# A change to a kernel

A Trainium2 kernel in raw Bass. Each change is traced through the code before it is run; then its result is given, and at the end why.

## The inputs

From the reference program:

~~~python
kernel_name = 'mk_perceiver_d1_seqx_r2_9a9650'
~~~

The reference program's inputs, by name, type and shape:

~~~text
x: float32 [16, 64, 512]
ctx_768: float32 [16, 1601, 384]
L0_xattn_ln1_g: float32 [512]
L0_xattn_ln1_b: float32 [512]
L0_xattn_ln2_g: float32 [384]
L0_xattn_ln2_b: float32 [384]
L0_xattn_Wq: float32 [512, 512]
L0_xattn_bq: float32 [512]
L0_xattn_Wk: float32 [384, 512]
L0_xattn_bk: float32 [512]
L0_xattn_Wv: float32 [384, 512]
L0_xattn_bv: float32 [512]
L0_xattn_Wo: float32 [512, 512]
L0_xattn_bo: float32 [512]
L0_attn_Wq: float32 [512, 512]
L0_attn_bq: float32 [512]
L0_attn_Wk: float32 [512, 512]
L0_attn_bk: float32 [512]
L0_attn_Wv: float32 [512, 512]
L0_attn_bv: float32 [512]
L0_attn_Wo: float32 [512, 512]
L0_attn_bo: float32 [512]
L0_attn_rel_emb: float32 [1023, 32]
L0_ffn_W1: float32 [2048, 512]
L0_ffn_b1: float32 [2048]
L0_ffn_W2: float32 [512, 2048]
L0_ffn_b2: float32 [512]
~~~

## The kernel

This version passes the check below. Parts that the changes do not touch are left out, as marked.

~~~python
from contextlib import ExitStack
import concourse.bass as bass
from concourse import mybir
F32 = mybir.dt.float32
F16 = mybir.dt.float16
BF16 = mybir.dt.bfloat16
ALU = mybir.AluOpType
ACT = mybir.ActivationFunctionType
AX = mybir.AxisListType
P = 128
def build_program(nc, A, out, dump=None):
    B, L, D = A["x"].shape
    _, S, DC = A["ctx_768"].shape
    E = A["L0_xattn_Wq"].shape[1]
    ROWS = B * L
    NT = ROWS // P
    KD, KC, KE = D // P, DC // P, E // P
    FT = S // P
    TAIL = S - FT * P
    NJ = FT + 1
    GROUPS = [range(0, 4), range(4, 9), range(9, NJ)]
    NG = len(GROUPS)
    GROUP_OF = {j: g for g, js in enumerate(GROUPS) for j in js}
    BANKT = 512 // L
    SCALE = float(E) ** -0.5
    EPS = 1e-5
    ctx = ExitStack()
    with ctx:
        def sb(name, shape, dt=F32, stack=ctx):
            return stack.enter_context(nc.sbuf_tensor(name, shape, dt))
        def sem(name):
            return ctx.enter_context(nc.semaphore(name))
        bank = [ctx.enter_context(nc.psum_tensor(f"bank{i}", [P, 512], F32)) for i in range(2)]
# ... lines 34 to 39 stand in the diff
        ones_h = sb("ones_h", [P, P], F16)
        minus_half = sb("minus_half", [P, 16])
        x_sb = sb("x_sb", [P, NT, D])
        VEC = {}
        rows = 0
        for key, n in (("xattn_ln1_g", KD), ("xattn_ln1_b", KD), ("xattn_bq", KE), ("xattn_bk", KE),
                       ("xattn_ln2_g", KC), ("xattn_ln2_b", KC), ("xattn_bv", KE), ("attn_bq", KD),
                       ("attn_bk", KD), ("ffn_b1", A["L0_ffn_b1"].shape[0] // P)):
            VEC[key] = (rows, n)
            rows += n
        NVEC = rows
        vec = sb("vec", [P, NVEC])
        vec_s = sb("vec_s", [P, NVEC])
        def cols(key, c):
            return vec_s[:, VEC[key][0] + c:VEC[key][0] + c + 1]
        def col(key, c):
            return vec[:, VEC[key][0] + c:VEC[key][0] + c + 1]
        yT_all = sb("yT_all", [P, KD, ROWS])
        cT = yT_all[:, 0:KC, :]
        sel_b = sb("sel_b", [P, P], BF16)
        t_vec = sb("t_vec", [P, KE])
        u_const = sb("u_const", [P, KC])
        c_const = sb("c_const", [P, 1])
        sv_vec = sb("sv_vec", [P, KE])
        AREA = 173 * 1024 + 288
        area = sb("area", [P, AREA // 4])
        def carve(at, shape, dt=F32):
            size = 1
            for n in shape[1:]:
                size *= n
            size *= mybir.dt.size(dt)
            assert at % 4 == 0 and at + size <= AREA, (at, size)
            v = area[0:shape[0], at // 4:(at + size + 3) // 4]
            v = v if dt == F32 else v.bitcast(dt)
            if len(shape) > 2:
                letters = "abcde"[:len(shape) - 1]
                v = v.rearrange(f"p ({' '.join(letters)}) -> p {' '.join(letters)}", **{l: n for l, n in zip(letters[1:], shape[2:])})
            return v, at + (size + 3) // 4 * 4
        at = 0
        wq, at = carve(at, [P, KD, E])
        wk, at = carve(at, [P, KC, E])
        wqT, at = carve(at, [P, KE, D])
        wkT, at = carve(at, [P, KE, DC + 1])
        wqk, at = carve(at, [P, KD, DC + 1])
# ... lines 84 to 88 left out
        xwvo, at = carve(at, [P, KC, D])
# ... lines 90 to 94 left out
        xvo_bias, at = carve(at, [P, D])
# ... lines 96 to 98 left out
        H = D // A["L0_attn_rel_emb"].shape[1]
        DH = D // H
        HC = P // DH
        HP = H // 2
        REL = 2 * L
        MAXP = (A["L0_attn_rel_emb"].shape[0] + 1) // 2
        rows16, _ = carve(at, [P, 5, H])
        rel_rows, at = carve(at, [REL, HC, DH])
        relbd, at = carve(at, [P, HC, REL])
        xbo, at = carve(at, [P, D])
        abo, at = carve(at, [P, D])
        fb2, at = carve(at, [P, D])
        small, at = carve(at, [P, 64])
# ... lines 112 to 120 left out
        a_all, at = carve(at, [P, B, NPART * KC + 1, L], BF16)
# ... lines 122 to 137 left out
        mxa, at = carve(at, [P, L])
        mxb, at = carve(at, [P, L])
        mx, at = carve(at, [P, P])
        mq, at = carve(at, [L, 1])
        mbc, at = carve(at, [P, L])
        rz, at = carve(at, [P, L])
        at = 0
        awq, at = carve(at, [P, KD, D])
        awk, at = carve(at, [P, KD, D])
        awv, at = carve(at, [P, KD, D])
        awo, at = carve(at, [P, KD, D])
        assert at <= DENSE_KEPT
        at = DENSE_BIG
        w1T, at = carve(at, [P, KD, F], F16)
        w2T, at = carve(at, [P, KF, D], F16)
        c2T, at = carve(at, [P, KC, P])
        yn, at = carve(at, [P, D])
        yT, at = carve(at, [P, KD, P])
        q2T, at = carve(at, [P, KD, P])
        kbd, at = carve(at, [P, KD, 2, HC, L])
        vbd, at = carve(at, [P, HP, 2, 2, DH])
        anti_f, _ = carve(at, [P, P])
        gs, at = carve(at, [P, H, REL])
        rsk, at = carve(at, [P, H, L])
        early_wraw = [carve(at + i * WPIECE * 4, [P, WPIECE])[0] for i in range(2)]
        ssb, at = carve(at, [P, H, L])
        psb, at = carve(at, [P, H, L])
        ptT, at = carve(at, [P, HP, P])
        ctxT, at = carve(at, [P, KD, P])
        zn, at = carve(at, [P, D])
        zh, at = carve(at, [P, KD, P], F16)
        zl, at = carve(at, [P, KD, P], F16)
        wneg, _ = carve(at, [P, WPIECE], F16)
        wter = [carve(at + (i + 1) * WPIECE * 2, [P, WPIECE], F16)[0] for i in range(3)]
        gf, at = carve(at, [P, KF, P])
        gh, at = carve(at, [P, KF, P], F16)
        gl, at = carve(at, [P, KF, P], F16)
        xb2, at = carve(at, [P, D])
        ot, at = carve(at, [P, D])
        xc, at = carve(at, [P, D])
        zc, at = carve(at, [P, D])
        wraw = [None, None]
        for i in range(2):
            wraw[i], at = carve(at, [P, WPIECE])
        wraw += early_wraw
        def sm(a, n=1):
            return small[:, a:a + n]
        STAT1, MV1, VE1, RS1, STAT2, MV2, VE2, RS2 = 0, 6, 8, 9, 10, 16, 18, 19
        WSUM, WSCALE, WTHR, WNTHR, BMAX, FS, FINV, BEXP = 20, 28, 30, 32, 39, 40, 41, 42
# ... lines 187 to 192 stand in the diff
            xvo_loaded wo_ps wo_out sel_ready raw_tail_zero bn_done aggr_done var_ready negmu_ready rstd_ready nb_ready xn_done hi_ready lo_ready
            tp_ready evac_done score_done max_a max_b max_tail max_all maxT_ready maxq_ready maxbc_ready maxbc_copied
            sub_done exp_done ph_ready pl_ready pv_done rz_ready c_ready out_stored
            dense_loaded rows_loaded abv_loaded zeros_done rel_ps rel_step ab_step wsum_done wthr_ready neg_done ter_done turned_w_ps turned_w
            small_done
            c2_ready o_ps o_taken yT_ps yT_taken q2_ps q2_taken k2_ps k2_taken v2_ps v2_taken
            g_ps g_taken g_stored r_loaded s_ps s_step clip_done radd_done rowmax_done rowsub_done rowexp_done rowsum_done
            inv_step pn_done pt_ps pt_taken ctx_ps ctx_taken ao_ps ao_taken zT_ps zh_taken zT_taken f_ps gelu_done
            gh_ready gl_ready0 gl_ready1 out_ps out_ready x1_step st1 ag1 va1 rs1 y_ready st2 ag2 va2 rs2 z_ready xb_ready
            xb2_ready stored ab2_step""".split()
        s = {n: sem(n) for n in names}
        raw_loaded = [[sem(f"raw_loaded{u}{g}") for g in range(NG)] for u in range(2)]
        x_loaded = [sem(f"x_loaded{h}") for h in range(2)]
        wsum_loaded = [sem(f"wsum_loaded{i}") for i in range(4)]
        wraw_loaded = [sem(f"wraw_loaded{i}") for i in range(4)]
# ... lines 208 to 214 stand in the diff
        OUT_S = OUT_WQT + KE
        OUT_T = OUT_S + KE
        OUT_QK = OUT_T + KD
        OUT_UC = OUT_QK + 1
        OUT_C = OUT_UC + 1
        XVO_TURNED, XVO_ROW = KE, KE + KC + 1
        WO_OUT = KE
        XVO_EARLY = KE + 2
        EXTRA = {0: ("fold", 0, tb[2], ("a_fp32", KC + 1)),
                 2: ("fold", 1, tb[3], ("a_fp32", KC + 1)),
                 4: ("xvo", XVO_EARLY, u_ps, ("wo_out", WO_OUT + XVO_EARLY - 2)),
                 6: ("fold", 2, tb[2], ("a_fp32", NAF + 1)),
                 8: ("xvo", XVO_EARLY + 1, tb[3], ("a_fp32", NAF + 2)),
                 10: ("fold", 3, u_ps, ("wo_out", WO_OUT + XVO_EARLY)),
                 12: ("xvo", XVO_EARLY + 2, tb[2], ("a_fp32", NAF + 3))}
        FBANK = [wr, ww, wr, ww]
        TURN_AT = [{"k": [0], "relative": [1, 2], "values": [3]},
                   {"scores": [4], "xattn_o": [5], "y_turn": [6], "q": [7], "k": [8], "relative": [9], "att_turn": [10, 11],
                    "values": [12], "att_values": [13], "att_o": [14, 15]}]
        W_BUF = [0, 1, 2, 3, 0, 1, 0, 1]
        W_BEFORE = {4: 0, 5: 1, 6: 4, 7: 5}
        NW = 8
        def w_piece(i):
            if i < NW // 2:
                return A["L0_ffn_W1"].rearrange("(c p) e -> p c e", p=P)[:, 4 * i:4 * i + 4, :]
            return A["L0_ffn_W2"].rearrange("(c p) e -> p c e", p=P)[:, i - 4:i - 3, :]
        def before(k, u):
            return (k, 0) if u == 1 else (k - 1, 1)
        def after(k, u):
            return (k, 1) if u == 0 else (k + 1, 0)
        def turned(u, j):
            return bank[(u + j) % 2][:, 0:KC * P].bitcast(F16).rearrange("p (h c k) -> p h c k", h=2, c=KC)
        PV_AT = {j: (2, [j + 5]) for j in range(8)}
        PV_AT |= {9: (1, [0, 1]), 10: (1, [2]), 11: (1, [3]), 12: (1, [4])}
        def back(k, u, d):
            return (k, u) if d == 0 else back(*before(k, u), d - 1)
        def at_least(eng, semaphore, value):
            if not (isinstance(value, int) and value <= 0):
                eng.wait_ge(semaphore, value)
        def wait_alone(eng, semaphore, value):
# ... lines 255 to 257 left out
        def rows(t):
            return slice(t * P, (t + 1) * P) if isinstance(t, int) else bass.ds(t * P, P)
# ... lines 260 to 272 left out
        def _(sp):
            sp.dma_start(wk[:, :, :], A["L0_xattn_Wk"].rearrange("(c p) e -> p c e", p=P)).then_inc(s["wk_loaded"], 16)
            sp.dma_start(wq[:, :, :], A["L0_xattn_Wq"].rearrange("(c p) e -> p c e", p=P)).then_inc(s["wq_loaded"], 16)
            for key, (r, n) in VEC.items():
                sp.dma_start(vec_rows[r:r + n, :], A["L0_" + key].rearrange("(c p) -> c p", p=P)).then_inc(s["vec_loaded"], 16)
            for t in range(NT):
                sp.dma_start(x_sb[:, t, :], A["x"].rearrange("b l d -> (b l) d")[t * P:(t + 1) * P, :]).then_inc(x_loaded[t // (NT // 2)], 16)
            def load_group(n, u, g):
# ... lines 281 to 283 left out
                sp.dma_start(raw[u][:, js[0]:js[-1] + 1, :], full[:, js[0]:js[-1] + 1, :]).then_inc(raw_loaded[u][g], 16)
                if g == NG - 1:
                    tail = ctx_in[n, FT * P:S, :] if isinstance(n, int) else ctx_in[bass.ds(n, 1), FT * P:S, :].squeeze(0)
                    sp.dma_start(raw[u][0:TAIL, FT, :], tail).then_inc(raw_loaded[u][g], 16)
            for g in range(NG):
                load_group(0, 0, g)
            sp.wait_ge(s["prep_ps"], 2 * KE + KD + 4)
            sp.dma_start(xwv, A["L0_xattn_Wv"].rearrange("(c p) e -> p c e", p=P)).then_inc(s["xvo_loaded"], 16)
            sp.dma_start(xwo, A["L0_xattn_Wo"].rearrange("(c p) e -> p c e", p=P)).then_inc(s["xvo_loaded"], 16)
            sp.wait_ge(s["xT_ready"], NT)
            for g in range(NG):
                load_group(1, 1, g)
            def load_a(n, u):
                sp.dma_start(acur[u][:, :, :], a_all[:, n, :, :] if isinstance(n, int) else
                             a_all[:, bass.ds(n, 1), :, :].squeeze(1)).then_inc(acur_loaded[u], 16)
            sp.wait_ge(s["a_part"], NAF)
            load_a(0, 0)
            load_a(1, 1)
            def load_next(k, u, between=None):
                for g in range(NG):
                    wait_alone(sp, s["lo_ready"], NJ * 2 * k + NJ * u + GROUPS[g][-1] + 1)
# ... lines 305 to 307 left out
                wait_alone(sp, s["score_done"], NJ * 2 * k + NJ * (u + 1))
                load_a(2 * k + 2 + u, u)
            def load_for_sum(i):
                if i >= 4:
                    sp.wait_ge(s["wsum_done"], i - 3)
                src = w_piece(i)
                sp.dma_start(wsum_raw[:, i % 4, :].rearrange("p (c e) -> p c e", c=src.shape[1]), src).then_inc(wsum_loaded[i % 4], 16)
            load_next(0, 0)
            load_next(0, 1)
            sp.wait_ge(s["a_part"], 2 * NAF)
            sp.wait_ge(s["wo_ps"], XVO_ROW + 1)
            for i in range(4):
                load_for_sum(i)
            first_rel = MAXP - 1 - L
            for h in range(HC):
                sp.dma_start(rel_rows[:, h, :], A["L0_attn_rel_emb"][first_rel:first_rel + REL, :]).then_inc(s["rows_loaded"], 16)
            for dst, key in ((xbo, "xattn_bo"), (abo, "attn_bo"), (fb2, "ffn_b2")):
                sp.dma_start(dst, A["L0_" + key].partition_broadcast(P)).then_inc(s["rows_loaded"], 16)
            def more_for_sum(g):
                load_for_sum(4 + g)
                if g == NG - 1:
                    load_for_sum(NW - 1)
            load_next(1, 0, more_for_sum)
            load_next(1, 1)
            sp.wait_ge(s["wsum_done"], NW)
            for dst, key in ((awq, "attn_Wq"), (awk, "attn_Wk"), (awv, "attn_Wv"), (awo, "attn_Wo")):
                sp.dma_start(dst, A["L0_" + key].rearrange("(c p) e -> p c e", p=P)).then_inc(s["dense_loaded"], 16)
            with sp.Fori(2, B // 2 - 1) as k:
                load_next(k, 0)
                load_next(k, 1)
            sp.wait_ge(s["c_ready"], B)
            def load_w(i):
                if i in W_BEFORE:
                    sp.wait_ge(s["ter_done"], W_BEFORE[i] + 1)
                src = w_piece(i)
                sp.dma_start(wraw[W_BUF[i]].rearrange("p (c e) -> p c e", c=src.shape[1]), src).then_inc(wraw_loaded[W_BUF[i]], 16)
            for i in range(4):
                load_w(i)
            sp.wait_ge(s["xb_ready"], 1)
            sp.dma_start(abv, A["L0_attn_bv"].partition_broadcast(P)).then_inc(s["abv_loaded"], 16)
            for i in range(4, 6):
# ... lines 349 to 355 stand in the diff
                for v in range(2):
                    src = bass.AP(tensor=skew.tensor, offset=v * L * H * REL + L - 1, ap=[[H * REL - 1, L], [REL, H], [1, L]])
                    sp.dma_start(rsk[v * L:(v + 1) * L, :, :], src).then_inc(s["r_loaded"], 16)
            def store(t):
                wait_alone(sp, s["out_ready"], t + 1)
                sp.dma_start(out_rows[rows(t), :], ot).then_inc(s["stored"], 16)
            def dense(t, c1, c2, c3):
                if c1:
                    skew_store(t)
                    skew_load(t)
                if isinstance(t, int) and t == 0:
                    for i in range(6, NW):
                        load_w(i)
                if c3:
                    store(t - 2)
            run_dense(sp, dense)
            sp.wait_ge(s["stored"], 16 * NT)
        @block.gpsimd
        def _(pool):
            pool.memset(ones_f[:, :], 1.0).then_inc(s["consts_ready"], 1)
            pool.memset(minus_half[:, :], -0.5).then_inc(s["consts_ready"], 1)
            pool.wait_ge(s["consts_ready"], 2)
            pool.affine_select(out=ident_f[:, :], in_=ones_f[:, :], compare_op=ALU.is_equal, fill=0.0, base=0,
                               pattern=[[-1, P]], channel_multiplier=1).then_inc(s["ident_ready"], 1)
            pool.memset(sel_b[:, :], 0.0).then_inc(s["sel_ready"], 1)
            pool.wait_ge(s["sel_ready"], 1)
            for row in (0, 64, 96):
                pool.memset(sel_b[row:row + 1, :], 1.0).then_inc(s["sel_ready"], 1)
            pool.wait_ge(s["sel_ready"], 4)
            for i in range(4):
                sl = slice(NT // 2 * (i % 2), NT // 2 * (i % 2 + 1))
                pool.wait_ge(s["ln_var"], i + 1)
                pool.tensor_tensor(ln_r[:, sl], ln_ve[:, sl], minus_half[:, 0:NT // 2], ALU.pow).then_inc(s["ln_rstd"], 1)
            def rstd(k, u, g):
                n = 2 * k + u
                js = GROUPS[g]
                sl = slice(js[0], js[-1] + 1)
                pool.wait_ge(s["var_ready"], NG * n + g + 1)
                pool.tensor_tensor(rs[u][:, sl], ve[u][:, sl], minus_half[:, 0:len(js)], ALU.pow).then_inc(s["rstd_ready"], 1)
# ... lines 395 to 432 left out
            pool.wait_ge(s["rows_loaded"], 16 * (HC + 3))
# ... lines 434 to 441 left out
            def dense(t, c1, c2, c3):
# ... lines 443 to 446 left out
                if c2:
                    pw(VE2, RS2, t - 1, "va2", "rs2")
                    pool.wait_ge(s["ao_taken"], t)
                    at_least(pool, s["out_ready"], t - 1)
# ... lines 451 to 453 left out
        def _(act):
            act.wait_ge(s["ident_ready"], 1)
            act.copy(ident_h[:, :], ident_f[:, :]).then_inc(s["ident_ready"], 1)
            act.copy(ones_h[:, :], ones_f[:, :]).then_inc(s["ident_ready"], 1)
            act.wait_ge(s["vec_ready"], 2)
            for e in range(KE):
                act.wait_ge(s["prep_ps"], e + 1)
                act.copy(wkT[:, e, 0:DC], tb[e][:, 0:DC]).then_inc(s["prep_out"], 1)
            for e in range(KE):
                act.wait_ge(s["prep_ps"], KE + e + 1)
                act.copy(wqT[:, e, :], tb[e]).then_inc(s["prep_out"], 1)
# ... lines 465 to 470 left out
            for c in range(KD):
                act.wait_ge(s["prep_ps"], 2 * KE + 3 + c)
                act.activation(wqk[:, c, :], tb[c][:, 0:DC + 1], ACT.Identity, bias=0.0, scale=col("xattn_ln1_g", c)).then_inc(s["prep_out"], 1)
            act.wait_ge(s["prep_ps"], 2 * KE + KD + 4)
            act.copy(u_const[:, :], u_ps[:, 8:8 + KC]).then_inc(s["prep_out"], 1)
            act.copy(c_const[:, :], u_ps[:, 16:17]).then_inc(s["prep_out"], 1)
            def rows_out(h):
                for t in range(NT // 2 * h, NT // 2 * (h + 1)):
                    act.wait_ge(s["xT_ready"], t + 1)
                    act.copy(yT_all[:, :, t * P:(t + 1) * P], xb3[t % 3][:, :].rearrange("p (c r) -> p c r", c=KD)).then_inc(s["yT_out"], 1)
            def parts_out(h, part, cs=range(KC + 1)):
                HB = 512 // L
                for c in cs:
                    act.wait_ge(s["a_fp32"], NAF * h + (KC + 1) * part + c + 1)
                    if c < KC:
                        dst = a_all[:, h * HB:(h + 1) * HB, KC * part + c, :]
                        act.copy(dst, a_f[:, c, :].rearrange("p (b l) -> p b l", l=L)).then_inc(s["a_part"], 1)
                    else:
                        r = slice((0, 64, 96)[part], P)
                        act.copy(a_all[r, h * HB:(h + 1) * HB, NPART * KC, :],
                                 a_f[r, c, :].rearrange("p (b l) -> p b l", l=L)).then_inc(s["a_part"], 1)
            def xvo_out(i, src):
# ... lines 493 to 496 left out
                elif i <= XVO_TURNED:
                    act.copy(wvT[:, i - 1, :], src[:, 0:DC]).then_inc(s["wo_out"], 1)
# ... lines 499 to 501 left out
                else:
                    act.copy(xvo_bias, src[:, :]).then_inc(s["wo_out"], 1)
# ... lines 504 to 517 left out
            def high_part(k, u, j):
# ... lines 519 to 521 left out
                at_least(act, s["pv_done"], NJ * (n - 2) + j + 1 if not isinstance(n, int) or n >= 2 else 0)
                act.copy(xh[u][0:m, j, :], raw[u][0:m, j, :]).then_inc(s["hi_ready"], 1)
# ... lines 524 to 527 left out
            def p_high(k, u):
                n = 2 * k + u
                act.wait_ge(s["exp_done"], n + 1)
                act.copy(ph[u][:, :, :], pf[u][:, :, :]).then_inc(s["ph_ready"], 1)
# ... lines 532 to 560 left out
            step(1, 1, extra=3)
            with act.Fori(2, B // 2 - 1) as k:
                step(k, 0)
                step(k, 1)
            step(B // 2 - 1, 0)
            step(B // 2 - 1, 1)
            exps(B // 2 - 1, 1)
            p_high(B // 2 - 1, 1)
            def gelus(t, f4s):
                for f4 in f4s:
                    act.wait_ge(s["f_ps"], 4 * t + f4 + 1)
                    if f4 % 2 == 0:
                        at_least(act, s["gl_ready%d" % (f4 // 2)], t)
                    for f in range(4):
                        act.activation(gf[:, 4 * f4 + f, :], FBANK[f4][:, f * P:(f + 1) * P], ACT.Gelu, bias=col("ffn_b1", 4 * f4 + f),
                                       scale=1.0).then_inc(s["gelu_done"], 1)
            def row_exp(t):
                act.wait_ge(s["rowsub_done"], t + 1)
                act.activation(psb, ssb, ACT.Exp, bias=0.0, scale=1.0).then_inc(s["rowexp_done"], 1)
            def pt_out(t):
                for i in range(2):
                    act.wait_ge(s["pt_ps"], 2 * t + i + 1)
                    at_least(act, s["ctx_ps"], 2 * t)
                    act.copy(ptT[:, 4 * i:4 * i + 4, :].rearrange("p a b -> p (a b)"), gbank[i]).then_inc(s["pt_taken"], 1)
            def yT_out(t):
                act.wait_ge(s["yT_ps"], t + 1)
                at_least(act, s["v2_ps"], t)
                act.copy(yT.rearrange("p a b -> p (a b)"), ws[:, :]).then_inc(s["yT_taken"], 1)
            def q_out(t):
                act.wait_ge(s["q2_ps"], t + 1)
                for m in range(KD):
                    act.activation(q2T[:, m, :], wr[:, m * P:(m + 1) * P], ACT.Identity, bias=col("attn_bq", m), scale=1.0).then_inc(s["q2_taken"], 1)
            def k_out(t):
                if isinstance(t, int) and t == 0:
                    act.wait_ge(s["zeros_done"], 2)
                    act.wait_ge(s["small_done"], 1)
                act.wait_ge(s["k2_ps"], t + 1)
                for m in range(KD):
                    for h in range(HC):
# ... lines 600 to 611 stand in the diff
                act.copy(zh.rearrange("p a b -> p (a b)"), ww[:, :]).then_inc(s["zh_taken"], 1)
            def turned_out(t, place):
                if not isinstance(t, int) or t > 1:
                    return
                for g in TURN_AT[t].get(place, []):
                    act.wait_ge(s["turned_w_ps"], g + 1)
                    i, half = g // 2, g % 2
                    src = u_ps[:, :].bitcast(F16)
                    if i < NW // 2:
                        act.copy(w1T[:, 2 * half:2 * half + 2, 4 * i * P:4 * (i + 1) * P], src.rearrange("p (o f) -> p o f", o=2)).then_inc(s["turned_w"], 1)
                    else:
                        act.copy(w2T[:, 8 * half:8 * half + 8, (i - 4) * P:(i - 3) * P], src.rearrange("p (f o) -> p f o", f=8)).then_inc(s["turned_w"], 1)
            def dense(t, c1, c2, c3):
                turned_out(t, "scores")
                turned_out(t, "xattn_o")
                if c3:
                    z_out(t - 2)
                    gelus(t - 2, range(3))
                if c1:
                    yT_out(t)
                turned_out(t, "y_turn")
                if c3:
                    gelus(t - 2, [3])
                if c2:
                    row_exp(t - 1)
                if c1:
                    q_out(t)
# ... lines 639 to 645 stand in the diff
                for place in ("att_turn", "values", "att_values", "att_o"):
                    turned_out(t, place)
            run_dense(act, dense)
        @block.tensor
        def _(pe):
            pe.wait_ge(s["ident_ready"], 3)
            pe.wait_ge(s["vec_loaded"], 16 * len(VEC))
            pe.transpose(max_ps[:, 0:NVEC], vec_rows[:, :], ident_f[0:NVEC, 0:NVEC]).then_inc(s["vec_T"], 1)
            pe.wait_ge(s["wk_loaded"], 16)
            for e in range(KE):
                for c in range(KC):
                    ins = pe.transpose(tb[e][:, c * P:(c + 1) * P], wk[:, c, e * P:(e + 1) * P], ident_f[:, :])
                ins.then_inc(s["prep_ps"], 1)
            pe.wait_ge(s["wq_loaded"], 16)
            for e in range(KE):
                pe.wait_ge(s["prep_out"], e + 1)
                for c in range(KD):
                    ins = pe.transpose(tb[e][:, c * P:(c + 1) * P], wq[:, c, e * P:(e + 1) * P], ident_f[:, :])
                ins.then_inc(s["prep_ps"], 1)
            pe.wait_ge(s["vec_ready"], 2)
            for n, (w, vec_key, kk) in enumerate(((wk, "xattn_ln2_b", KC), (wq, "xattn_ln1_b", KD))):
                for e in range(KE):
                    for c in range(kk):
                        ins = pe.matmul(u_ps[:, KE * n + e:KE * n + e + 1], w[:, c, e * P:(e + 1) * P], col(vec_key, c),
                                        start=(c == 0), stop=(c == kk - 1))
                ins.then_inc(s["prep_ps"], 1)
            pe.wait_ge(s["prep_out"], OUT_S)
            for c in range(KD):
                for e in range(KE):
                    ins = pe.matmul(tb[c][:, 0:DC + 1], wqT[:, e, c * P:(c + 1) * P], wkT[:, e, :], start=(e == 0), stop=(e == KE - 1))
                ins.then_inc(s["prep_ps"], 1)
            pe.wait_ge(s["prep_out"], OUT_T)
            for m in range(KC):
                for e in range(KE):
                    ins = pe.matmul(u_ps[:, 8 + m:9 + m], wkT[:, e, m * P:(m + 1) * P], t_vec[:, e:e + 1], start=(e == 0), stop=(e == KE - 1))
            ins.then_inc(s["prep_ps"], 1)
            for e in range(KE):
                ins = pe.matmul(u_ps[:, 16:17], t_vec[:, e:e + 1].to_broadcast([P, P]), wkT[:, e, DC:DC + 1], start=(e == 0), stop=(e == KE - 1))
            ins.then_inc(s["prep_ps"], 1)
            def turn_rows(h):
                for t in range(NT // 2 * h, NT // 2 * (h + 1)):
                    pe.wait_ge(s["ln_done"], NT + t + 1)
                    at_least(pe, s["yT_out"], t - 2)
# ... lines 689 to 725 left out
            for m in range(KC + 1):
                fold(0, m, tb[m])
            turn_rows(1)
            pe.wait_ge(s["yT_out"], NT)
            for i in range(XVO_EARLY):
                at_least(pe, s["wo_out"], WO_OUT + i - 2 if i >= 2 else 0)
                xvo(i, (u_ps, max_ps)[i % 2])
            def turn(k, u, j):
                n, m = 2 * k + u, P if j < FT else TAIL
                pe.wait_ge(s["lo_ready"], NJ * n + j + 1)
                at_least(pe, s["evac_done"], NJ * n + j - 1)
# ... lines 737 to 741 left out
            def scores(k, u, j):
                n, m = 2 * k + u, P if j < FT else TAIL
                if j == 0:
# ... lines 745 to 750 left out
                    at_least(pe, s["sub_done"], n - 1)
                    pe.wait_ge(acur_loaded[u], 16 * (k + 1))
                if j % BANKT == 0:
                    w = min(BANKT, NJ - j)
                    o = scores_ps[u][:, j * L:(j + w) * L].rearrange("p (t q) -> p t q", t=w)
# ... lines 756 to 758 left out
                for c in range(KC):
                    for h, parts in ((0, range(3)), (1, range(2))):
                        for part in parts:
                            ins = pe.matmul(scores_ps[u][0:m, j * L:(j + 1) * L], xT[(u + j) % 2][:, h, c, 0:m],
# ... lines 763 to 772 left out
            def products(k, u, js):
                n = 2 * k + u
                if js[0] == 0:
                    pe.wait_ge(s["pl_ready"], n + 1)
                    at_least(pe, s["c_ready"], n)
# ... lines 778 to 818 left out
            def small_sums():
                pe.wait_ge(s["rel_step"], 1)
                pe.wait_ge(s["rows_loaded"], 16 * (HC + 3))
                pe.matmul(wr[:, 0:REL], rel_rows.rearrange("r h d -> r (h d)"), anti_f[:, :], start=True, stop=True).then_inc(s["rel_ps"], 1)
# ... lines 823 to 825 left out
                pe.transpose(gbank[0][0:1, 0:P], sm(BMAX), ident_f[:, :]).then_inc(s["rel_ps"], 1)
                pe.wait_ge(s["ab_step"], 2)
                pe.matmul(gbank[1][:, 0:2], ones_f[0:1, :], small[0:1, 44:46], start=True, stop=True).then_inc(s["rel_ps"], 1)
            def turn_w(t, place):
                if not isinstance(t, int) or t > 1:
                    return
                for g in TURN_AT[t].get(place, []):
                    i, half = g // 2, g % 2
                    pe.wait_ge(s["ter_done"], i + 1)
                    at_least(pe, s["turned_w"], g)
# ... lines 836 to 839 left out
            def xattn_o(t):
                pe.wait_ge(s["c2_ready"], t + 1)
                at_least(pe, s["ao_taken"], t - 1)
# ... lines 843 to 845 left out
            def att_scores(t):
                pe.wait_ge(s["k2_taken"], KD * HC * (t + 1))
                pe.wait_ge(s["q2_taken"], KD * (t + 1))
                at_least(pe, s["ctx_taken"], 4 * t)
                for c in range(KD):
                    for v in range(2):
                        ins = pe.matmul(scores_ps[0][v * L:(v + 1) * L, c * HC * L:(c + 1) * HC * L], q2T[:, c, v * L:(v + 1) * L],
# ... lines 853 to 866 left out
            def att_turn(t):
                pe.wait_ge(s["pn_done"], t + 1)
                for i in range(2):
                    for q in range(4):
                        hp = 4 * i + q
                        ins = pe.transpose(gbank[i][:, q * P:(q + 1) * P], psb[:, 2 * hp:2 * hp + 2, :].rearrange("p a b -> p (a b)"), ident_f[:, :])
                    ins.then_inc(s["pt_ps"], 1)
            def y_turn(t):
                pe.wait_ge(s["y_ready"], t + 1)
                for c in range(KD):
                    ins = pe.transpose(ws[:, c * P:(c + 1) * P], yn[:, c * P:(c + 1) * P], ident_f[:, :])
                ins.then_inc(s["yT_ps"], 1)
            def ffn_out(t, half):
                pe.wait_ge(s["gl_ready%d" % half], t + 1)
                if half == 0:
                    at_least(pe, s["out_ready"], t)
                for f in range(KF // 2 * half, KF // 2 * (half + 1)):
                    for g in (gh, gl):
                        ins = pe.matmul(u_ps[:, :], g[:, f, :], w2T[:, f, :], start=(f == 0 and g is gh), stop=(f == KF - 1 and g is gl))
                if half == 1:
                    ins.then_inc(s["out_ps"], 1)
            def att_values(t):
                pe.wait_ge(s["pt_taken"], 2 * (t + 1))
                pe.wait_ge(s["v2_taken"], 4 * (t + 1))
                for i in range(2):
                    for q in range(4):
                        hp = 4 * i + q
                        ins = pe.matmul(scores_ps[0][:, hp * P:(hp + 1) * P], vbd[:, hp, :, :, :].rearrange("p a b c -> p (a b c)"), ptT[:, hp, :],
                                        start=True, stop=True)
                    ins.then_inc(s["ctx_ps"], 1)
            def q_or_k(t, dst, w, done, c3):
                pe.wait_ge(s["yT_taken"], t + 1)
                if c3:
                    pe.wait_ge(s["gelu_done"], KF * (t - 2) + (12 if w is awq else 16))
                for m in range(KD):
                    for c in range(KD):
                        ins = pe.matmul(dst[:, m * P:(m + 1) * P], w[:, c, m * P:(m + 1) * P], yT[:, c, :], start=(c == 0), stop=(c == KD - 1))
                ins.then_inc(s[done], 1)
            def att_o(t):
                pe.wait_ge(s["ctx_taken"], 4 * (t + 1))
                for c in range(KD):
                    ins = pe.matmul(ws[:, :], ctxT[:, c, :], awo[:, c, :], start=(c == 0), stop=(c == KD - 1))
                ins.then_inc(s["ao_ps"], 1)
# ... lines 910 to 919 stand in the diff
                    ins = pe.matmul(wr[:, :], yT[:, c, :], awv[:, c, :], start=(c == 0), stop=(c == KD - 1))
                ins.then_inc(s["v2_ps"], 1)
            def z_turn(t):
                pe.wait_ge(s["z_ready"], t + 1)
                for c in range(KD):
                    ins = pe.transpose(ww[:, c * P:(c + 1) * P], zn[:, c * P:(c + 1) * P], ident_f[:, :])
                ins.then_inc(s["zT_ps"], 1)
            def dense(t, c1, c2, c3):
                if c2:
                    att_scores(t - 1)
                turn_w(t, "scores")
                if c3:
                    z_turn(t - 2)
                if c1:
                    xattn_o(t)
                if isinstance(t, int) and t == 0:
                    small_sums()
                turn_w(t, "xattn_o")
                if c3:
                    if isinstance(t, int) and t == 2:
                        pe.wait_ge(s["turned_w"], 2 * NW)
                    ffn_in(t - 2, range(3))
                if c1:
                    pe.wait_ge(s["o_taken"], t + 1)
                    y_turn(t)
                turn_w(t, "y_turn")
                if c3:
                    ffn_in(t - 2, [3])
                if c1:
                    if isinstance(t, int) and t == 0:
                        pe.wait_ge(s["small_done"], 1)
                    at_least(pe, s["v2_taken"], 4 * t)
                    q_or_k(t, wr, awq, "q2_ps", c3)
                    turn_w(t, "q")
                    q_or_k(t, ww, awk, "k2_ps", c3)
                    turn_w(t, "k")
                if c3:
                    ffn_out(t - 2, 0)
                if c1 and not c3:
                    values(t)
                if c1:
                    relative(t)
# ... lines 962 to 968 stand in the diff
                    values(t)
                turn_w(t, "values")
                if c2:
                    att_values(t - 1)
                turn_w(t, "att_values")
                if c3:
                    ffn_out(t - 2, 1)
                if c2:
                    att_o(t - 1)
                turn_w(t, "att_o")
            run_dense(pe, dense)
        @block.vector
        def _(dve):
            def stats(k, u, j):
                m, g = P if j < FT else TAIL, GROUP_OF[j]
                if j == GROUPS[g][0]:
                    dve.wait_ge(raw_loaded[u][g], (32 if g == NG - 1 else 16) * (k + 1))
                dve.bn_stats(st[u][0:m, j, :], raw[u][0:m, j, :]).then_inc(s["bn_done"], 1)
            def gather(k, u, j):
                n, m = 2 * k + u, P if j < FT else TAIL
                if isinstance(n, int):
                    dve.wait_ge(s["bn_done"], NJ * n + j + 1)
                dve.bn_aggr(mv[u][0:m, j, :], st[u][0:m, j, :]).then_inc(s["aggr_done"], 1)
                if j == GROUPS[GROUP_OF[j]][-1]:
                    variances(k, u, GROUP_OF[j])
            def variances(k, u, g):
                n, js = 2 * k + u, GROUPS[g]
                sl = slice(js[0], js[-1] + 1)
                dve.wait_ge(s["aggr_done"], NJ * n + js[-1] + 1)
                dve.tensor_scalar(nb[u][:, sl], mv[u][:, sl, 0], -1.0, None, ALU.mult).then_inc(s["negmu_ready"], 1)
                dve.tensor_scalar(ve[u][:, sl], mv[u][:, sl, 1], EPS, None, ALU.add).then_inc(s["var_ready"], 1)
            def early_stats():
                dve.wait_ge(s["raw_tail_zero"], 3)
                for j in range(NJ - 1):
                    stats(0, 0, j)
                for j in range(NJ - 2):
                    gather(0, 0, j)
            dve.wait_ge(s["vec_T"], 1)
            dve.tensor_copy(vec[:, :], max_ps[:, 0:NVEC]).then_inc(s["vec_ready"], 1)
            dve.tensor_scalar(vec_s[:, :], max_ps[:, 0:NVEC], SCALE, None, ALU.mult).then_inc(s["vec_ready"], 1)
# ... lines 1009 to 1040 left out
            def weights(h, c, src):
                dve.wait_ge(s["uc_ready"], (KC + 1) * h + c + 1)
                at_least(dve, s["a_part"], NAF * h)
# ... lines 1044 to 1048 left out
            def leave(h, part, cs=range(KC + 1)):
                HB = 512 // L
                for c in cs:
                    dve.wait_ge(s["a_part"], NAF * h + (KC + 1) * (part - 1) + c + 1)
                    r = slice(0, P) if c < KC else slice((0, 64, 96)[part], P)
# ... lines 1054 to 1056 left out
            for c in range(KC + 1):
                weights(0, c, tb[c])
            for part in range(1, NPART):
                leave(0, part)
            def evacuate(k, u, j, taken):
# ... lines 1062 to 1065 left out
                at_least(dve, s["score_done"], NJ * n + j - 1)
                dve.tensor_copy(xT[(u + j) % 2][:, :, :, 0:m], turned(u, j)[:, :, :, 0:m]).then_inc(s["evac_done"], 1)
            def tiles_of(u, lo, hi):
                return scores_ps[u][:, lo * L:hi * L].rearrange("p (t q) -> p q t", q=L)
# ... lines 1070 to 1073 left out
            def max_rest(k, u):
# ... lines 1075 to 1078 left out
                dve.tensor_tensor(mxb[0:TAIL, :], mxb[0:TAIL, :], scores_ps[u][0:TAIL, FT * L:NJ * L], ALU.max).then_inc(s["max_tail"], 1)
# ... lines 1080 to 1090 left out
            def subtract_max(k, u):
                n = 2 * k + u
                dve.wait_ge(s["maxbc_copied"], n + 1)
                at_least(dve, s["pl_ready"], n - 1)
                dve.tensor_tensor(pf[u][:, :, :], scores_ps[u][:, 0:NJ * L].rearrange("p (t q) -> p t q", q=L),
# ... lines 1096 to 1147 left out
            def small_values():
                dve.wait_ge(s["rel_ps"], 3)
                dve.tensor_reduce(small[0:1, 44:45], gbank[0][0:1, 0:P], AX.X, ALU.max).then_inc(s["inv_step"], 1)
                dve.tensor_reduce(small[0:1, 45:46], gbank[0][0:1, 0:P], AX.X, ALU.max).then_inc(s["inv_step"], 1)
                dve.wait_ge(s["inv_step"], 2)
                dve.tensor_scalar(ksc[:, :], vec[:, VEC["attn_bk"][0]:VEC["attn_bk"][0] + KD], DH ** -0.5, None, ALU.mult).then_inc(s["ab_step"], 1)
# ... lines 1154 to 1161 left out
                link2(dve.tensor_scalar(sm(BEXP), gbank[1][:, 0:1], float(D), None, ALU.add))
# ... lines 1163 to 1165 left out
                link2(dve.memset(relbd, 0.0))
                for h in range(HC - 1):
                    link2(dve.tensor_copy(relbd[h * DH:(h + 1) * DH, h, :], wr[h * DH:(h + 1) * DH, 0:REL]))
                dve.tensor_copy(relbd[(HC - 1) * DH:, HC - 1, :], wr[(HC - 1) * DH:, 0:REL]).then_inc(s["small_done"], 1)
            def ternary(i):
                dve.wait_ge(s["wthr_ready"], 2)
                dve.wait_ge(wraw_loaded[W_BUF[i]], 16 * (W_BUF[:i + 1].count(W_BUF[i])))
                at_least(dve, s["ter_done"], i)
                dve.tensor_scalar(wneg, wraw[W_BUF[i]], sm(WNTHR + i // 4), None, ALU.is_lt).then_inc(s["neg_done"], 1)
                dve.wait_ge(s["neg_done"], i + 1)
                at_least(dve, s["turned_w_ps"], 2 * (i - 2))
# ... lines 1177 to 1181 left out
            def c2(t):
                at_least(dve, s["o_ps"], t)
# ... lines 1184 to 1194 left out
            def softmax_a(t):
                dve.wait_ge(s["s_ps"], t + 1)
                at_least(dve, s["rowexp_done"], t)
                dve.tensor_scalar(ssb.rearrange("p a b -> p (a b)"), scores_ps[0][:, :], 1e5, -1e5, ALU.min, ALU.max).then_inc(s["clip_done"], 1)
                dve.wait_ge(s["clip_done"], t + 1)
# ... lines 1200 to 1225 left out
            def x2(t):
                dve.wait_ge(s["x1_step"], t + 1)
                dve.wait_ge(s["ao_ps"], t + 1)
                at_least(dve, s["xb2_ready"], t)
# ... lines 1230 to 1232 left out
            def gelu_parts(t, half):
                sl = slice(KF // 2 * half, KF // 2 * (half + 1))
                dve.wait_ge(s["gelu_done"], KF * t + KF // 2 * (half + 1))
                if half == 0:
                    at_least(dve, s["out_ps"], t)
# ... lines 1238 to 1241 left out
            def ctx_out(t):
                dve.wait_ge(s["ctx_ps"], 2 * (t + 1))
                pv = scores_ps[0][:, :].rearrange("p (hc two r) -> p two hc r", two=2, r=P)
# ... lines 1245 to 1248 left out
            def v_out(t):
                dve.wait_ge(s["v2_ps"], t + 1)
                src = wr[:, :].rearrange("p (hp v d) -> p hp v d", v=2, d=DH)
                bias = abv.rearrange("p (hp v d) -> p hp v d", v=2, d=DH)
                for v in range(2):
                    for b2 in range(2):
                        r = slice(b2 * L, (b2 + 1) * L)
# ... lines 1256 to 1260 left out
            def result(t):
                dve.wait_ge(s["out_ps"], t + 1)
                dve.wait_ge(s["xb2_ready"], t + 1)
                at_least(dve, s["stored"], 16 * t)
# ... lines 1265 to 1320 left out
~~~

## The check

Each version is built for the chip and then run in the instruction-level simulator with its race detector on. The run must end, and the outputs must be finite and agree with the reference within bounds. A version can fail by a data race, a semaphore race, a deadlock, NaN or inf, wrong values, a read of memory that it has not written, or a refusal by the build. The simulator fills memory that was never written with NaN and refuses most reads of bytes that still belong to an earlier tile.

## Change 1, to the kernel above

~~~diff
--- before.py
+++ after.py
@@ -34,6 +34,7 @@
         scores_ps = [ctx.enter_context(nc.psum_tensor(f"scores_ps{i}", [P, 1024], F32)) for i in range(2)]
         u_ps = ctx.enter_context(nc.psum_tensor("u_ps", [P, 512], F32))
         max_ps = ctx.enter_context(nc.psum_tensor("max_ps", [P, 512], F32))
+        tb = [scores_ps[0][:, 0:512], scores_ps[0][:, 512:1024], scores_ps[1][:, 0:512], scores_ps[1][:, 512:1024]]
         ones_f = sb("ones_f", [P, P])
         ident_f = sb("ident_f", [P, P])
         ident_h = sb("ident_h", [P, P], F16)
@@ -187,6 +188,7 @@
         ksc = sm(48, KD)
         skew = nc.dram_tensor("skew", (P, H * REL), F32, kind="Internal").ap()
         ws, wr, ww = bank[0], bank[1], max_ps
+        rel_bank = [tb[2], tb[3], tb[0], tb[1]]
         gbank = [scores_ps[1][:, 0:512], scores_ps[1][:, 512:1024]]
         names = """consts_ready ident_ready vec_loaded vec_T vec_ready wq_loaded wk_loaded
             ln_stat ln_aggr ln_var ln_rstd ln_done xT_ready yT_out prep_ps prep_out uc_ready a_fp32 a_part
@@ -208,7 +210,6 @@
         acur_loaded = [sem(f"acur_loaded{u}") for u in range(2)]
         ctx_in = A["ctx_768"]
         NAF = NPART * (KC + 1)
-        tb = [scores_ps[0][:, 0:512], scores_ps[0][:, 512:1024], scores_ps[1][:, 0:512], scores_ps[1][:, 512:1024]]
         xb3 = [bank[0], bank[1], max_ps]
         OUT_WKT = KE
         OUT_WQT = OUT_WKT + KE
@@ -349,7 +350,7 @@
                 load_w(i)
             def skew_store(t):
                 at_least(sp, s["radd_done"], t)
-                sp.wait_ge(s["g_taken"], KD * (t + 1))
+                sp.wait_ge(s["g_taken"], HC * (t + 1))
                 sp.dma_start(skew, gs.rearrange("p h r -> p (h r)")).then_inc(s["g_stored"], 16)
             def skew_load(t):
                 sp.wait_ge(s["g_stored"], 16 * (t + 1))
@@ -600,12 +601,12 @@
                         act.activation(kbd[h * DH:(h + 1) * DH, m, :, h, :],
                                        ww[h * DH:(h + 1) * DH, m * P:(m + 1) * P].rearrange("p (b j) -> p b j", b=2), ACT.Identity,
                                        bias=ksc[h * DH:(h + 1) * DH, m:m + 1], scale=DH ** -0.5).then_inc(s["k2_taken"], 1)
-            def g_out(t, cs):
-                for c in cs:
-                    act.wait_ge(s["g_ps"], KD * t + c + 1)
-                    if c == cs[0]:
-                        at_least(act, s["g_stored"], 16 * t)
-                    act.copy(gs[:, HC * c:HC * (c + 1), :].rearrange("p a b -> p (a b)"), gbank[c % 2]).then_inc(s["g_taken"], 1)
+            def g_out(t):
+                act.wait_ge(s["g_ps"], HC * (t + 1))
+                at_least(act, s["g_stored"], 16 * t)
+                g4 = gs.rearrange("p (c h) r -> p c h r", h=HC)
+                for h in range(HC):
+                    act.copy(g4[:, :, h, :], rel_bank[h][:, :].rearrange("p (c r) -> p c r", r=REL)).then_inc(s["g_taken"], 1)
             def z_out(t):
                 act.wait_ge(s["zT_ps"], t + 1)
                 at_least(act, s["f_ps"], 4 * t)
@@ -639,7 +640,7 @@
                     turned_out(t, "q")
                     k_out(t)
                     turned_out(t, "k")
-                    g_out(t, range(KD))
+                    g_out(t)
                 turned_out(t, "relative")
                 if c2:
                     pt_out(t - 1)
@@ -910,10 +911,13 @@
             def relative(t):
                 pe.wait_ge(s["q2_taken"], KD * (t + 1))
                 at_least(pe, s["pt_taken"], 2 * (t - 1))
+                at_least(pe, s["clip_done"], t)
                 for c in range(KD):
-                    if c >= 2:
-                        pe.wait_ge(s["g_taken"], KD * t + c - 1)
-                    pe.matmul(gbank[c % 2], q2T[:, c, :], relbd.rearrange("p h r -> p (h r)"), start=True, stop=True).then_inc(s["g_ps"], 1)
+                    for h in range(HC):
+                        r = slice(h * DH, (h + 1) * DH)
+                        ins = pe.matmul(rel_bank[h][:, c * REL:(c + 1) * REL], q2T[r, c, :], relbd[r, h, :], start=True, stop=True)
+                        if c == KD - 1:
+                            ins.then_inc(s["g_ps"], 1)
             def values(t):
                 pe.wait_ge(s["q2_taken"], KD * (t + 1))
                 for c in range(KD):
@@ -962,7 +966,7 @@
                 turn_w(t, "relative")
                 if c2:
                     if c1:
-                        pe.wait_ge(s["g_taken"], KD * (t + 1))
+                        pe.wait_ge(s["g_taken"], HC * (t + 1))
                     att_turn(t - 1)
                 turn_w(t, "att_turn")
                 if c1 and c3:
~~~

### Trace

1. The diff, hunk by hunk.
- Hunks 1 and 3: `tb` moves up to follow the PSUM allocations, with the same four views.
- Hunk 2: new `rel_bank = [tb[2], tb[3], tb[0], tb[1]]`, which is both halves of `scores_ps[1]` (the `gbank` bytes), then both halves of `scores_ps[0]`.
- Hunk 4: `skew_store` waits on `g_taken` for `HC * (t + 1)` in place of `KD * (t + 1)`.
- Hunks 5 and 6: `g_out(t)` waits on `g_ps` for `HC * (t + 1)`, then makes HC copies from `rel_bank[h]` into a strided view of `gs`.
- Hunk 7: `relative` gains a wait on `clip_done` and loses the `g_taken` wait. It issues KD × HC matmuls on partition slices of `q2T` and `relbd`, and increments `g_ps` when `c == KD - 1`.
- Hunk 8: the PE wait before `att_turn` uses HC.

2. Sizes. `wqT[:, e, :]` is copied from a 512-wide `tb[e]`, so D = 512 and KD = 4. `hp` runs over 0..7, so HP = 8, H = 16, DH = 32 and HC = 4. Two batches of L fill P, so L = 64 and REL = 128. The old output of HC × REL = 512 columns filled one `gbank` half, which agrees.

3. Names. `tb` now stands after `scores_ps` and before `rel_bank`, so it is defined at its first use. Closed.

4. Counts. `g_ps` rises by 4 per tile, from the four matmuls with c = 3. `g_out` waits for 4 at t = 0, 8 at t = 1 and 4·NT at the last tile. `g_taken` rises by 4 per tile. Since HC = KD = 4, the waits in hunks 4 and 8 keep their values. The Trainium skill, "TensorE: Matmul & The Clock Gate", states that matmuls start and end in program order, so the fourth increment covers all 16 matmuls. Every wait can be met.

5. Operand legality. Slice `r` starts at partitions 0, 32, 64 and 96, with K = 32, M = 128 and N = 128. Both SBUF operands start at the same partition. The same page gives 0/32/64/96 as the row tile positions and says that different row tiles run concurrently. The Trainium skill, "PSUM — Partial Sum Buffer", warns that different row tiles must not write one bank at once. Row tile h writes only `rel_bank[h]`, and the four views are four separate 2 KiB banks, so no two row tiles of `relative` share a bank.

6. Values. `relbd` is zeroed, and only `relbd[h*DH:(h+1)*DH, h, :]` is filled. The old product for head HC·c + h was therefore the contraction over those 32 partitions, which is what the new matmul computes. Each matmul has `start=True, stop=True`, which clears the written bits of its bank but leaves the data, and nothing accumulates. The copy puts bank h, columns c·128 onward, at `g4[:, c, h, :]`, which is head 4c + h, as before. All 512 columns of each bank are written before they are read.

7. `scores_ps[1]`, write side. Does `relative(t)` overwrite `gbank` before `pt_out(t - 2)` has read it? That function leaves `pt_taken` at 2(t − 1), and the unchanged wait asks for exactly that. The copies of `g_out(t - 1)` are covered too. For t ≥ 2, step t − 1 had c1 and c2, so PE waited on `g_taken` ≥ 4t. For t = 1, step 0 had no such wait, which step 10 takes up. Afterwards `att_turn(t - 1)` writes `gbank` behind `g_taken` ≥ 4(t + 1).

8. `scores_ps[0]` before `relative(t)`. In step t, `att_scores(t - 1)` writes it, and `softmax_a(t - 1)` reads it in the clip, which raises `clip_done` to t. The new `at_least(pe, s["clip_done"], t)` orders the write after that read. The clip depends on `s_ps` and on `rowexp_done` ≥ t − 1, both from earlier work, so no cycle forms. `ctx_out(t - 2)` is covered by the `ctx_taken` wait in `att_scores(t - 1)`. At t = 0 the wait is dropped. The earlier readers there belong to the cross-attention phase, and `relative(0)` follows `xattn_o(0)` with its `c2_ready` wait. Those lines are partly left out.

9. `scores_ps[0]` after `relative(t)`, for t ≥ 1. The next writer is `att_values(t - 1)` in the same step. It comes after `pe.wait_ge(s["g_taken"], HC * (t + 1))`, which runs because c1 and c2 both hold. All four copies have completed by then. Closed for t = 1 up to the last tile with c1.

10. The same question for t = 0. Step 0 has c1 only, since c2 works on tile t − 1. So the `g_taken` wait, which sits under `if c2:`, is not issued. The next PE write to `scores_ps[0]` is `att_scores(0)`, first in step 1. What orders it after the reads of `rel_bank[2]` and `rel_bank[3]` in `g_out(0)`?
- `k2_taken` ≥ 16 and `q2_taken` ≥ 4: ACT raises both in `q_out(0)` and `k_out(0)`, before `g_out(0)` in its program.
- `ctx_taken` ≥ 0: dropped by `at_least`.
- The `turn_w(0, "relative")` waits: step 11.

11. `TURN_AT[0]` gives `"relative": [1, 2]` and `"values": [3]`. PE therefore waits on `turned_w` ≥ 1, then ≥ 2, then ≥ 3. ACT runs `turned_out(0, "k")` for g = 0, then `g_out(0)`, then `turned_out(0, "relative")` for g = 1 and 2. The value 1 comes before `g_out(0)`. The values 2 and 3 come from ACT copies issued after the four `g_out(0)` copies. PE passes those waits in step 0, before `att_scores(0)`. The ScalarE queue is strict FIFO by the PSUM page already named, and the copy for g = 1 itself waits on `turned_w_ps` ≥ 2. These later copies on the same engine are what hold PE back. The link is to a later ACT instruction, not to `g_taken` itself. It still places the write of `att_scores(0)` behind ACT work that starts after the PSUM reads were issued and streamed. The same chain covers `relative(1)` against `g_out(0)` on `gbank`, a dependence the diff does not alter.

12. `small_values` reads `gbank[0]` and `gbank[1]` on DVE at t = 0. PE waits on `small_done` ≥ 1 before `q_or_k`, and so before `relative(0)`. The same wait orders the writes of `relbd`.

13. The removed wait. `g_taken` ≥ KD·t + c − 1 guarded the reuse of two banks within a tile. Each bank region is now written once per tile and read only after the last matmul, so nothing depended on it. ACT reads no bank of `rel_bank` while PE writes it.

14. `gs`. `g_stored` ≥ 16t is still waited for before the first copy, and the store waits for all four copies.

15. Weighing. Counts, values and bank assignment hold, and no certain fault was found. The riskiest new access is the read of `scores_ps[0]` in `g_out(0)` against `att_scores(0)`. It is closed by `at_least(pe, s["turned_w"], g)` for g = 2 and 3, through ACT order. A race report there is the main risk, and a refusal of the slice at partition 96 is a lesser one. The forecast is a pass.

Verdict before the run: it passes the check (chance of passing: 62 in 100).

### Result

The version passed the check.

## Why change 1 passed

A near version failed with a data race:

~~~text
PsumBankConflict: PSUM bank conflict (core 0): PE WRITE(scores_ps1) and the earlier PE WRITE(scores_ps1) both use PSUM bank 4, partitions 0-31, and nothing orders them: the earlier instruction is PE instruction #6969 and engine PE is only synchronized with PE instructions through #6940. PSUM collision: two Tensor Engine matmuls from different row tiles (stationary operands at SBUF partitions 0 and 32, tiling mode 32x128) write the same PSUM bank quadrant (partitions 0-127 and 0-127) without ordering. The PE array runs different row tiles of one tiling mode concurrently; on trn2 this is NRT error 1004 (PSUM_COLLISION) at 4 or more fp32 columns per matmul and silently wrong sums at 1-2 columns [cut]
~~~

From that version to this one (the hunks that bear on the fault; 5 others are left out):

~~~diff
--- before.py
+++ after.py
@@ -188,4 +189,5 @@
         skew = nc.dram_tensor("skew", (P, H * REL), F32, kind="Internal").ap()
         ws, wr, ww = bank[0], bank[1], max_ps
+        rel_bank = [tb[2], tb[3], tb[0], tb[1]]
         gbank = [scores_ps[1][:, 0:512], scores_ps[1][:, 512:1024]]
         names = """consts_ready ident_ready vec_loaded vec_T vec_ready wq_loaded wk_loaded
@@ -601,10 +602,10 @@
                                        ww[h * DH:(h + 1) * DH, m * P:(m + 1) * P].rearrange("p (b j) -> p b j", b=2), ACT.Identity,
                                        bias=ksc[h * DH:(h + 1) * DH, m:m + 1], scale=DH ** -0.5).then_inc(s["k2_taken"], 1)
-            def g_out(t, cs):
-                for c in cs:
-                    act.wait_ge(s["g_ps"], KD * t + c + 1)
-                    if c == cs[0]:
-                        at_least(act, s["g_stored"], 16 * t)
-                    act.copy(gs[:, HC * c:HC * (c + 1), :].rearrange("p a b -> p (a b)"), gbank[c % 2]).then_inc(s["g_taken"], 1)
+            def g_out(t):
+                act.wait_ge(s["g_ps"], HC * (t + 1))
+                at_least(act, s["g_stored"], 16 * t)
+                g4 = gs.rearrange("p (c h) r -> p c h r", h=HC)
+                for h in range(HC):
+                    act.copy(g4[:, :, h, :], rel_bank[h][:, :].rearrange("p (c r) -> p c r", r=REL)).then_inc(s["g_taken"], 1)
             def z_out(t):
                 act.wait_ge(s["zT_ps"], t + 1)
@@ -911,11 +912,11 @@
                 pe.wait_ge(s["q2_taken"], KD * (t + 1))
                 at_least(pe, s["pt_taken"], 2 * (t - 1))
+                at_least(pe, s["clip_done"], t)
                 for c in range(KD):
-                    if c >= 2:
-                        pe.wait_ge(s["g_taken"], KD * t + c - 1)
                     for h in range(HC):
                         r = slice(h * DH, (h + 1) * DH)
-                        ins = pe.matmul(gbank[c % 2][:, h * REL:(h + 1) * REL], q2T[r, c, :], relbd[r, h, :], start=True, stop=True)
-                    ins.then_inc(s["g_ps"], 1)
+                        ins = pe.matmul(rel_bank[h][:, c * REL:(c + 1) * REL], q2T[r, c, :], relbd[r, h, :], start=True, stop=True)
+                        if c == KD - 1:
+                            ins.then_inc(s["g_ps"], 1)
             def values(t):
                 pe.wait_ge(s["q2_taken"], KD * (t + 1))
~~~

The riskiest place is the matmul in `relative`. The slices `q2T[r, c, :]` and `relbd[r, h, :]` start at partitions 0, 32, 64 and 96, so the four values of h are four row tiles. The deciding rule stands in the message and in the Trainium skill, "PSUM — Partial Sum Buffer": row tiles of one tiling mode run concurrently and must not write one bank quadrant without ordering.

The near version wrote `gbank[c % 2][:, h * REL:(h + 1) * REL]`. For c = 0, the matmuls of h = 0 and h = 1 both went to the first half of `scores_ps[1]`. The message reports such a pair: two writes to one bank of `scores_ps1`, with stationary operands at partitions 0 and 32. The original kernel also wrote `gbank[c % 2]`, but with one matmul over all 128 partitions, a single row tile.

This version writes `rel_bank[h][:, c * REL:(c + 1) * REL]`, and `rel_bank = [tb[2], tb[3], tb[0], tb[1]]` holds four separate 512-column banks, one per row tile. Borrowing `scores_ps[0]` adds a reader to respect, and `at_least(pe, s["clip_done"], t)` holds the writes behind the clip in `softmax_a`. `act.wait_ge(s["g_ps"], HC * (t + 1))` keeps the copies behind all 16 matmuls. A run on the chip: not run.

The trace in hindsight. Step 5 decided it: each row tile writes its own bank. Step 11 holds: in the printed lines, `att_scores(0)` is ordered after `g_out(0)` by the waits on `turned_w` ≥ 2 and ≥ 3, which the copies for g = 1 and g = 2 raise. Step 2 inferred L = 64 and D = 512; step 8 at t = 0 rested on left-out lines. The run settles both doubts of step 15, the first for the simulator only: no race report on `g_out(0)`, no refusal at partition 96.

To carry over. When a full 128-partition matmul is split into 32-partition slices, check that each row tile writes a PSUM bank of its own or that the writes of different row tiles to one bank quadrant are ordered, since disjoint columns of one bank quadrant are not enough. For every bank borrowed to do so, find the wait on its last reader and on its next writer, the first trip included.
